# A change to a kernel

A Trainium2 kernel in raw Bass. Each change is traced through the code before it is run; then its result is given, and at the end why.

## The inputs

The reference program's inputs, by name, type and shape:

~~~text
L0_attn_x: float32 [4, 2048, 256]
L0_attn_W_qkv: float32 [256, 768]
L0_attn_b_qkv: float32 [768]
L0_attn_A_qkv: float32 [256, 8]
L0_attn_B_qkv: float32 [8, 768]
L0_attn_W_proj: float32 [256, 256]
L0_attn_b_proj: float32 [256]
L0_attn_A_proj: float32 [256, 8]
L0_attn_B_proj: float32 [8, 256]
L0_ffn_attn_mask: bool [1024, 1024]
L0_ffn_Wg: float32 [256, 16]
L0_ffn_Wq: float32 [16, 256, 64]
L0_ffn_bq: float32 [16, 64]
L0_ffn_Wkv: float32 [16, 256, 128]
L0_ffn_bkv: float32 [16, 128]
L0_ffn_Wo: float32 [16, 64, 256]
L0_ffn_bo: float32 [256]
L0_ffn_ln_g: float32 [256]
L0_ffn_ln_b: float32 [256]
L1_attn_Wqkv: float32 [768, 256]
L1_attn_bqkv: float32 [768]
L1_attn_Wout: float32 [256, 256]
L1_attn_bout: float32 [256]
L1_attn_proj: float32 [16, 16, 64]
L1_ffn_Wg: float32 [256, 16]
L1_ffn_bg: float32 [16]
L1_ffn_W1: float32 [16, 256, 1024]
L1_ffn_b1: float32 [16, 1024]
L1_ffn_W2: float32 [16, 1024, 256]
L1_ffn_b2: float32 [16, 256]
~~~

## The kernel

This version passes the check below. Parts that the changes do not touch are left out, as marked.

~~~python
from contextlib import ExitStack
import concourse.bass as bass
from concourse import mybir
F32 = mybir.dt.float32
BF16 = mybir.dt.bfloat16
I32 = mybir.dt.int32
ALU = mybir.AluOpType
ACT = mybir.ActivationFunctionType
AX = mybir.AxisListType.X
P = 128
B, N, C = 4, 2048, 256
TOK = B * N
H, D = 16, 16
CH = C // P
SUP = 512
TS = SUP // P
NS = TOK // SUP
HG = 4
NG = H // HG
HW = 32
KB = N // P
PARTS = 3
QROWS = (0, 0, 0, 1, 1, 2)
KROWS = (0, 1, 2, 0, 1, 0)
SR = 16 * len(QROWS)
SRM = SR + PARTS
# ... lines 27 to 32 stand in the diff
        self.sems = []
    def __enter__(self):
        return self
    def __exit__(self, *error):
# ... lines 37 to 40 left out
    def sb(self, name, shape, dt=F32):
        return self.ctx.enter_context(self.nc.sbuf_tensor(f"{self.tag}_{name}", list(shape), dt))
    def ps(self, name, shape, dt=F32):
        return self.ctx.enter_context(self.nc.psum_tensor(f"{self.tag}_{name}", list(shape), dt))
    def sem(self, name):
        self.sems.append(self.nc.alloc_semaphore(f"{self.tag}_{name}"))
        return self.sems[-1]
    def pool_dma_sem(self, name):
        return self.nc.alloc_semaphore(f"{self.tag}_{name}")
    def block(self):
        return self.ctx.enter_context(self.nc.Block())
def wait_alone(eng, semaphore, value):
    eng.wait_ge(semaphore, value)
    eng.nop(nofuse=True)
def identity(nc, pool, tile, ready):
    pool.memset(tile[:, :], 0.0).then_inc(ready, 1)
    pool.wait_ge(ready, 1)
    pool.affine_select(out=tile[:, :], in_=tile[:, :], compare_op=ALU.not_equal, fill=1.0, base=0,
                       pattern=[[-1, P]], channel_multiplier=1).then_inc(ready, 1)
def stage_qkv(nc, x, w, w_bias, a_t, b_up, q_parts, k_parts, v_rows):
    with Core(nc, "qkv") as m:
# ... lines 62 to 70 left out
        full = m.sb("full", [P, 2, SUP])
        rest = m.sb("rest", [P, 2, SUP])
        part = m.sb("part", [P, 4, PARTS, SUP], BF16)
# ... lines 74 to 78 left out
        const_in = m.sem("const_in")
        x_in = [m.pool_dma_sem(f"x_in{par}") for par in range(2)]
# ... lines 81 to 95 left out
        block = m.block()
        @block.sync
        def _(sp):
# ... lines 99 to 104 left out
            with sp.Fori(0, NS // 2) as i:
                for par in range(2):
                    t = 2 * i + par
                    for r in range(4):
                        dst = (q_parts if r < 2 else k_parts)[:, (r % 2) * P:(r % 2 + 1) * P, bass.ds(t * SUP, SUP)]
# ... lines 110 to 112 left out
                    dst = v_rows[bass.ds(t * SUP, SUP), :].rearrange("(j p) n -> p j n", p=P)
# ... lines 114 to 118 left out
        def _(pool):
            identity(nc, pool, ident, ident_ready)
            pool.memset(vout[:, :, :, :, D:HW], 0.0).then_inc(ones_set, 1)
            pool.wait_ge(ones_set, 1)
            pool.memset(vout[:, :, :, :, D:D + 1], 1.0).then_inc(ones_set, 1)
            for par in range(2):
                pool.dma_start(xin[:, par], x[par * SUP:(par + 1) * SUP, :].rearrange("(j p) c -> p j c", p=P)).then_inc(x_in[par], 16)
            with pool.Fori(1, NS // 2) as i:
                for par in range(2):
                    pool.wait_ge(xt_made, CH * (2 * i + par - 1))
                    rows = bass.ds((2 * i + par) * SUP, SUP)
                    pool.dma_start(xin[:, par], x[rows, :].rearrange("(j p) c -> p j c", p=P)).then_inc(x_in[par], 16)
        @block.tensor
        def _(pe):
# ... lines 133 to 174 left out
        def _(act):
            with act.Fori(0, NS // 2) as i:
                for par in range(2):
                    t = 2 * i + par
                    act.wait_ge(xt_made, CH * t + 1)
                    act.activation(xt[:, par, 0], pt[:, 0], ACT.Copy).then_inc(xt_read_a, 1)
                    for r in range(4):
                        act.wait_ge(qk_made, 4 * t + r + 1)
                        act.wait_ge(low_made, (4 * t + r - 1) if r >= 2 else 4 * t)
                        act.wait_ge(qk_out[r], 16 * t)
                        act.activation(full[:, r % 2], pq[:, r % 2], ACT.Identity, bias=bias_col[:, r:r + 1])
                        act.activation(part[:, r, 0], pq[:, r % 2], ACT.Identity,
                                       bias=bias_col[:, r:r + 1]).then_inc(qk_read, 1)
# ... lines 188 to 224 left out
def stage_attention(nc, q_parts, k_parts, v_rows, m_rows, ctx_out):
    with Core(nc, "att") as m:
# ... lines 227 to 267 left out
        PN, PK = N // NP, KB // NP
# ... lines 269 to 273 left out
        block = m.block()
# ... lines 275 to 453 left out
        def _(act):
# ... lines 455 to 474 left out
        def _(dve):
# ... lines 476 to 491 left out
            def step(n, k, one=True, two=True):
                if k < LAST_PIECES:
                    if one:
                        reduce(n + 1, k + AHEAD)
                        if k == LAST_PIECES - 1:
                            split(n + 1)
                elif two:
                    reduce(n + 2, k - LAST_PIECES)
                if k == LAST_PIECES + 1 and one:
                    dve.wait_ge(turned, n + 2)
                    if not (isinstance(n, int) and n == -1):
                        dve.wait_ge(m_stored, 16 * (n + 1))
                    dve.tensor_copy(mt[:, :], sm[0:PARTS * 16, 0, 0, 0:P // 2].bitcast(BF16)).then_inc(turn_read, 1)
# ... lines 505 to 516 left out
def stage_close(nc, tag, ctx_in, x, w, bias, x_out, xt_out, lora=None, gain=None, router=None, delta=0.0):
    with Core(nc, tag) as m:
        LNS = 3 if gain else 1
        RING = 4
        LAG = min(LNS + 2, RING)
# ... lines 522 to 538 left out
        xo_t = m.sb("xo_t", [P, 2, CH, SUP])
        tp = m.ps("tp", [P, 2, SUP])
        ta = m.ps("ta", [P, CH, SUP])
        OUT = 1 if router else 2
        to = m.ps("to", [P, OUT, SUP])
        py = m.ps("py", [P, 2, 2, C])
        if lora:
# ... lines 546 to 550 left out
        if gain:
            x1 = m.sb("x1", [P, RING, TS, C])
            s1 = m.sb("s1", [P, RING, TS, C])
# ... lines 554 to 563 stand in the diff
        lora_made = m.sem("lora_made")
        w_merged = m.sem("w_merged")
        c_in = [m.sem(f"c_in{par}") for par in range(2)]
        x_in = [m.sem(f"x_in{r}") for r in range(RING)]
# ... lines 568 to 583 left out
        gained = m.sem("gained")
        summed = m.sem("summed")
        xo_turned = m.sem("xo_turned")
# ... lines 587 to 596 stand in the diff
            with eng.Fori(1, NS // RING) as i:
                for r in range(RING):
                    step(RING * i + r, r)
            for t in range(NS, NS + LAG + (1 if router else 0)):
                step(t, t % RING)
        def live(u):
            return not isinstance(u, int) or 0 <= u < NS
        def wait(eng, semaphore, value):
            if not isinstance(value, int) or value > 0:
                eng.wait_ge(semaphore, value)
        @block.sync
        def _(sp):
            loads = [(w_in[:, :, :], w.rearrange("(c p) n -> p c n", p=P)), (bias_all[:, :], bias.partition_broadcast(P))]
            if lora:
                loads += [(at[:, :], lora[0]), (bu[:, :], lora[1])]
# ... lines 612 to 618 stand in the diff
                if live(t):
                    b, c = t // CPG, t % CPG
                    src = ctx_in[bass.ds(b * NG * P, NG * P), bass.ds(c * SUP, SUP)].rearrange("(g p) n -> p g n", p=P)
                    if not isinstance(t, int) or t > 1:
                        wait_alone(sp, turned, TS * (t - 1))
                    sp.dma_start(cin[:, r % 2], src).then_inc(c_in[r % 2], 16)
                    if not isinstance(t, int):
                        wait_alone(sp, z_made, 2 * (t - 3))
                    src = x[bass.ds(t * SUP, SUP), :]
                    sp.dma_start(xin[:, r], src.rearrange("(j p) c -> p j c", p=P)).then_inc(x_in[r], 16)
                u, ru = t - LAG, (r - LAG) % RING
                if live(u):
# ... lines 631 to 636 stand in the diff
        @block.gpsimd
        def _(pool):
            identity(nc, pool, ident, ident_ready)
            pool.wait_ge(ident_ready, 2)
# ... lines 641 to 646 stand in the diff
                    pool.tensor_tensor(xin[:, r], xin[:, r], bias_all[:, :].unsqueeze(1).to_broadcast([P, TS, C]),
                                       ALU.add).then_inc(x_biased, 1)
                u, ru = t - 3, (r - 3) % RING
                if gain and live(u):
                    pool.wait_ge(normed[1], TS * (u + 1))
                    pool.tensor_tensor(s1[:, ru], s1[:, ru], ln_g[:, :].unsqueeze(1).to_broadcast([P, TS, C]),
                                       ALU.mult).then_inc(scaled, 1)
# ... lines 654 to 660 stand in the diff
            pe.wait_ge(ident_ready, 2)
            if lora:
                for c in range(CH):
# ... lines 664 to 666 left out
            def turn_ctx(t, r, j):
                wait(pe, turn_read, TS * t + max(j - 1, 0))
# ... lines 669 to 671 left out
            def project(u, ru):
                pe.wait_ge(att_copied, CH * (u + 1))
                wait(pe, z_made, 2 * u)
                for j in range(TS):
                    for c in range(CH):
                        mm = pe.matmul(py[:, j // 2, j % 2], att_t[:, ru % 2, c, j * P:(j + 1) * P], wm[:, c],
# ... lines 678 to 680 left out
            def turn_att(t):
                pe.wait_ge(turn_read, TS * (t + 1))
                wait(pe, att_copied, CH * t)
# ... lines 684 to 687 left out
            def turn_out(u, ru):
                pe.wait_ge(normed[-1], TS * (u + 1))
                for c in range(CH):
                    wait(pe, xo_copied, CH * u + c + 1 - OUT if c or OUT == 1 else CH * u)
                    for j in range(TS):
                        mm = pe.transpose(to[:, c % OUT, j * P:(j + 1) * P], xo[:, ru, j, c * P:(c + 1) * P], ident[:, :])
                    mm.then_inc(xo_turned, 1)
            def route(u, ru):
                pe.wait_ge(xo_copied, CH * (u + 1))
# ... lines 697 to 704 stand in the diff
                    pe.wait_ge(c_in[r % 2], 16 * (t // 2 + 1))
                    turn_ctx(t, r, 0)
# ... lines 707 to 720 stand in the diff
            act.wait_ge(eps_set, 1)
            def deviation(q, u):
                act.wait_ge(mv_made[q], u + 1)
                act.activation(std[:, q], mv[:, q, :, 1], ACT.Sqrt, bias=eps[:, :]).then_inc(std_made[q], 1)
            def normalise(q, u, ru):
                src = (z, x1, s1)[q] if gain else z
                dst = (x1, s1, xo)[q] if gain else xo
                if q < LNS - 1:
                    wait(act, normed[-1], TS * (u + q - 2))
                else:
                    if not isinstance(u, int) or u >= RING:
                        act.wait_ge(xo_stored[ru], 16 * (u // RING))
                    wait(act, xo_turned, CH * (u + 1 + LNS - LAG))
                act.wait_ge(shift_made[q], u + 1)
                for j in range(TS):
                    act.activation(dst[:, ru, j], src[:, ru, j], ACT.Identity, bias=shift[:, q, j:j + 1],
                                   scale=rstd[:, q, j:j + 1]).then_inc(normed[q], 1)
            def copy_out(u, ru, c):
                if c == 0 and xt_out is not None:
                    if not isinstance(u, int) or u > 1:
                        act.wait_ge(xt_stored[ru % 2], 16 * (u // 2))
                if c == 0 and router:
                    wait(act, logit_made, u - 1)
                act.wait_ge(xo_turned, CH * u + c + 1)
                act.activation(xo_t[:, ru % 2, c], to[:, c % OUT], ACT.Copy).then_inc(xo_copied, 1)
            def step(t, r):
                u, ru = t - LAG, (r - LAG) % RING
                for q in reversed(range(1, LNS)):
# ... lines 749 to 760 stand in the diff
                    deviation(0, t - 2)
                    normalise(0, t - 2, (r - 2) % RING)
                if live(u) and xt_out is not None:
# ... lines 764 to 772 stand in the diff
                    act.wait_ge(xt_stored[par], 16 * (NS // 2))
        @block.vector
        def _(dve):
            if lora:
                dve.wait_ge(const_in, CONSTS)
                dve.wait_ge(lora_made, 1)
                for c in range(CH):
                    v = dve.scalar_tensor_tensor(out=wm[:, c], in0=py[:, c, 0], scalar=2.0, in1=w_in[:, c],
                                                 op0=ALU.mult, op1=ALU.add)
                v.then_inc(w_merged, 1)
            def moments(q, u, ru):
# ... lines 784 to 787 left out
                else:
                    dve.wait_ge(gained, u + 1)
                    dve.tensor_tensor(s1[:, ru], s1[:, ru], x1[:, ru], ALU.add).then_inc(summed, 1)
                    dve.wait_ge(summed, u + 1)
                src = (z, x1, s1)[q] if gain else z
# ... lines 793 to 795 left out
                wait(dve, std_made[q], u)
# ... lines 797 to 800 left out
            def scale(q, u):
                wait(dve, normed[q], TS * u)
                dve.wait_ge(std_made[q], u + 1)
                dve.reciprocal(rstd[:, q], std[:, q]).then_inc(rstd_made[q], 1)
                dve.wait_ge(rstd_made[q], u + 1)
                dve.scalar_tensor_tensor(out=shift[:, q], in0=mv[:, q, :, 0], scalar=-1.0, in1=rstd[:, q],
                                         op0=ALU.mult, op1=ALU.mult).then_inc(shift_made[q], 1)
            def divide(t, j):
# ... lines 809 to 812 left out
                if delta:
                    dve.tensor_scalar(den[:, j], d, delta, None, ALU.add).then_inc(den_made, 1)
                    dve.wait_ge(den_made, u + 1)
                    d = den[:, j]
                dve.reciprocal(rec[:, j], d).then_inc(rec_made, 1)
                dve.wait_ge(rec_made, u + 1)
                if j == 0:
                    wait(dve, att_turned, CH * t)
                dve.tensor_tensor(att[:, j].rearrange("p (h d) -> p h d", d=D), heads[:, :, 0:D],
                                  rec[:, j].unsqueeze(2).to_broadcast([P, H, D]), ALU.mult).then_inc(turn_read, 1)
            def join(u, ru):
                wait(dve, normed[0], TS * (u - 3))
                dve.wait_ge(x_biased, u + 1)
# ... lines 826 to 831 stand in the diff
                        part(q, t - 2 - q, *lane)
                norm(moments, 2, (r - 4) % RING)
                for j in (0, 1):
                    if live(t):
                        divide(t, j)
                norm(scale, 2)
                norm(moments, 1, (r - 3) % RING)
                for j in (2, 3):
                    if live(t):
                        divide(t, j)
                norm(scale, 1)
                norm(moments, 0, (r - 2) % RING)
# ... lines 844 to 851 stand in the diff
        RH = P // D
        ident = m.sb("ident", [P, P])
        v_bias = m.sb("v_bias", [P, C])
        bias_col = m.sb("bias_col", [P, 2 * CH])
        w = m.sb("w", [P, CH, 3 * C])
        bd = m.sb("bd", [P, CH, RH * MF])
# ... lines 858 to 864 left out
        kf = m.sb("kf", [P, TS, CH, RH * MF])
# ... lines 866 to 875 left out
        cleared = m.pool_dma_sem("cleared")
        const_in = m.sem("const_in")
# ... lines 878 to 893 left out
        block = m.block()
        QK = 2 * CH
        PJ = QK + 2 * E2
        CONSTS = 16 * (3 + H)
        def load(sp, t):
            sp.dma_start(xt[:, :, :], xt_in[:, bass.ds(t * SUP, SUP)].rearrange("(c p) n -> p c n", p=P)).then_inc(xt_in_sem, 16)
        def store(sp, t):
            b, c = t // CPG, t % CPG
            sp.wait_ge(ctx_read, TS * (t + 1))
            dst = ctx_out[bass.ds(b * NG * P, NG * P), bass.ds(c * SUP, SUP)]
            sp.dma_start(dst.rearrange("(g p) n -> p g n", p=P), ob[:, :, :]).then_inc(stored, 16)
        @block.sync
        def _(sp):
            sp.dma_start(w[:, :, :], w_t.rearrange("(c p) n -> p c n", p=P)).then_inc(const_in, 16)
            sp.dma_start(v_bias[:, :], bias[2 * C:3 * C].partition_broadcast(P)).then_inc(const_in, 16)
            sp.dma_start(bias_col[:, :], bias[0:2 * C].rearrange("(r p) -> p r", p=P),
                         allow_slow_non_contiguous=True).then_inc(const_in, 16)
            sp.wait_ge(zeroed, 1)
            for h in range(H):
                r, k = h // RH, h % RH
                sp.dma_start(bd[D * k:D * (k + 1), r, MF * k:MF * (k + 1)], proj[h]).then_inc(const_in, 16)
            load(sp, 0)
            with sp.Fori(1, NS) as t:
                sp.wait_ge(v_made, TS // 2 * t)
                load(sp, t)
                store(sp, t - 1)
            store(sp, NS - 1)
            sp.wait_ge(stored, 16 * NS)
        @block.gpsimd
        def _(pool):
# ... lines 924 to 929 left out
            pool.affine_select(out=mask[:, :], in_=mask[:, :], compare_op=ALU.is_ge, fill=0.0, base=0,
                               pattern=[[1, P]], channel_multiplier=-1).then_inc(zeroed, 1)
# ... lines 932 to 940 left out
            for k in range(4):
                dst = buf[k * TOK // 4:(k + 1) * TOK // 4, :].rearrange("(p j) c -> p (j c)", p=P)
# ... lines 943 to 946 left out
        def _(pe):
# ... lines 948 to 994 left out
            def delta(b, t, j):
# ... lines 996 to 1037 left out
        def _(act):
# ... lines 1039 to 1047 left out
            with act.Fori(0, NS) as t:
# ... lines 1049 to 1056 left out
                for j in range(TS):
# ... lines 1058 to 1060 left out
                    act.activation(ob[:, :, j * P:(j + 1) * P], oc[:, :, :], ACT.Copy).then_inc(ctx_read, 1)
        @block.vector
        def _(dve):
            dve.wait_ge(const_in, CONSTS)
# ... lines 1065 to 1067 left out
            def values(t, jj):
                dve.wait_ge(v_made, TS // 2 * t + jj + 1)
                src = pa[:, jj, 0:HG].rearrange("p k (s d) -> p (k s) d", d=D).rearrange("p (j h) d -> p j h d", h=H)
                dve.tensor_tensor(vv[:, 2 * jj:2 * jj + 2, :, 0:D], src, all_tiles, ALU.add).then_inc(v_read, 1)
            def masked(t, j, q):
# ... lines 1073 to 1075 left out
                for k in range(2):
                    part = slice(HG * k, HG * (k + 1))
                    dve.tensor_tensor(aw[:, q, part], pa[:, q, part], all_heads, ALU.mult).then_inc(aw_masked, 1)
            def advance(b, t, j):
# ... lines 1080 to 1082 left out
                for odd in range(2):
                    rows, cols = slice(MF * odd, MF * (odd + 1)), slice(HW * odd, HW * (odd + 1))
                    dve.tensor_tensor(state[rows, :, cols], pd[rows, :, cols], state[rows, :, cols],
                                      ALU.add).then_inc(state_made, 1)
            with dve.Fori(0, B) as b:
# ... lines 1088 to 1090 left out
                with dve.Fori(0, CPG) as s:
# ... lines 1092 to 1094 left out
                    for e in range(E2):
                        dve.wait_ge(pj_read, PJ * t + QK + e + 1)
                        for odd in range(2):
                            rows = slice(MF * odd, MF * (odd + 1))
# ... lines 1099 to 1101 left out
                    masked(t, 0, 1)
                    for j in range(TS):
                        if j + 1 < TS:
                            masked(t, j + 1, 0)
# ... lines 1106 to 1234 stand in the diff
        b1s = m.sb("b1s", [P, NE, FB])
        b2s = m.sb("b2s", [P, 2, C])
        xs = m.sb("xs", [P, 2, TS, C])
        w1s = m.sb("w1s", [P, 2, CH, FF])
        w2s = m.sb("w2s", [P, 2, FB, C])
        xt = m.sb("xt", [P, 2, CH, SUP])
        hid = m.sb("hid", [P, 2, FB, SUP])
        ys = m.sb("ys", [P, 2, TS, C])
        pt = m.ps("pt", [P, CH, SUP])
        ph = m.ps("ph", [P, 4, SUP])
        py = m.ps("py", [P, 2, 2, C])
        ident_ready = m.sem("ident_ready")
        const_in = m.sem("const_in")
        x_in = [m.sem(f"x_in{par}") for par in range(2)]
# ... lines 1249 to 1256 left out
        block = m.block()
        @block.sync
        def _(sp):
            def load(e, par):
                sp.dma_start(xs[:, par], buf[bass.ds(e * CAP, CAP), :].rearrange("(j p) c -> p j c", p=P)).then_inc(x_in[par], 16)
                for dst, src in ((w1s, w1), (w2s, w2)):
                    block_rows = src[bass.ds(e, 1)].rearrange("a (c p) n -> p (a c) n", p=P)
                    sp.dma_start(dst[:, par], block_rows).then_inc(w_in[par], 16)
                sp.dma_start(b2s[:, par], b2[bass.ds(e, 1), :].to_broadcast([P, C])).then_inc(w_in[par], 16)
            def store(e, par):
                sp.wait_ge(y_read, 2 * (e + 1))
                dst = y[bass.ds(e * CAP, CAP), :].rearrange("(j p) c -> p j c", p=P)
                sp.dma_start(dst, ys[:, par]).then_inc(stored[par], 16)
            sp.dma_start(b1s[:, :, :], b1_t).then_inc(const_in, 16)
# ... lines 1271 to 1281 left out
            for par in range(2):
                sp.wait_ge(stored[par], 16 * (NE // 2))
        @block.gpsimd
        def _(pool):
            identity(nc, pool, ident, ident_ready)
        @block.tensor
        def _(pe):
# ... lines 1289 to 1324 left out
        def _(act):
            act.wait_ge(const_in, 16)
            with act.Fori(0, NE // 2) as i:
                for par in range(2):
                    e = 2 * i + par
                    act.wait_ge(turned, CH * e + 1)
                    act.activation(xt[:, par, 0], pt[:, 0], ACT.Copy).then_inc(turn_read, 1)
                    act.wait_ge(turned, CH * e + 2)
                    act.activation(xt[:, par, 1], pt[:, 1], ACT.Copy).then_inc(turn_read, 1)
                    for f in range(0, FB, 2):
                        act.wait_ge(hid_made, FB * e + f + 1)
                        bias = b1s[:, bass.ds(e, 1), f:f + 1].rearrange("p a b -> p (a b)")
                        act.activation(hid[:, par, f], ph[:, f % 4], ACT.Relu, bias=bias).then_inc(hid_read[0], 1)
        @block.vector
        def _(dve):
            dve.wait_ge(const_in, 16)
            with dve.Fori(0, NE // 2) as i:
                for par in range(2):
                    e = 2 * i + par
                    for f in range(1, FB, 2):
                        dve.wait_ge(hid_made, FB * e + f + 1)
                        bias = b1s[:, bass.ds(e, 1), f:f + 1].rearrange("p a b -> p (a b)")
                        dve.tensor_scalar(hid[:, par, f], ph[:, f % 4], bias, 0.0, ALU.add, ALU.max).then_inc(hid_read[1], 1)
                    dve.wait_ge(stored[par], 16 * i)
                    dve.wait_ge(w_in[par], 48 * (i + 1))
                    for k in range(2):
                        dve.wait_ge(y_made, 2 * e + k + 1)
                        dve.tensor_tensor(ys[:, par, 2 * k:2 * k + 2], py[:, k], b2s[:, par].unsqueeze(1).to_broadcast([P, 2, C]),
                                          ALU.add).then_inc(y_read, 1)
def stage_combine(nc, x, y, slots, gates, out):
    with Core(nc, "comb") as m:
        RING = 4
        xs = m.sb("xs", [P, RING, TS, C])
# ... lines 1358 to 1366 left out
        x_in = [m.sem(f"x_in{r}") for r in range(RING)]
# ... lines 1368 to 1377 left out
        block = m.block()
        @block.sync
        def _(sp):
            def load(t, r):
                src = x[bass.ds(t * SUP, SUP), :]
                sp.dma_start(xs[:, r], src.rearrange("(j p) c -> p j c", p=P)).then_inc(x_in[r], 16)
            def store(t, r):
                sp.wait_ge(normed, TS * (t + 1))
                dst = out[bass.ds(t * SUP, SUP), :].rearrange("(j p) c -> p j c", p=P)
# ... lines 1387 to 1398 left out
        def _(pool):
            pool.memset(eps[:, :], LN_EPS).then_inc(eps_set, 1)
            for t in range(NS):
                r = t % RING
                pool.wait_ge(cleared, t + 1)
                for j in range(TS):
                    n = t * TS + j
                    pool.indirect_dma_start(ys[:, r, j], None, y, bass.IndirectOffsetOnAxis(ap=slots[:, n:n + 1], axis=0),
                                            bounds_check=TOK - 1, oob_is_err=False).then_inc(y_in[r], 16)
        @block.scalar
        def _(act):
# ... lines 1410 to 1430 left out
        def _(dve):
            def add(t, r):
# ... lines 1433 to 1449 left out
            def scale(t, r):
# ... lines 1451 to 1453 left out
                dve.reciprocal(rstd[:, r % 2], std[:, r % 2]).then_inc(rstd_made, 1)
                dve.wait_ge(rstd_made, t + 1)
                dve.scalar_tensor_tensor(out=shift[:, r % 2], in0=mv[:, r % 2, :, 0], scalar=-1.0, in1=rstd[:, r % 2],
                                         op0=ALU.mult, op1=ALU.mult).then_inc(shift_made, 1)
# ... lines 1458 to 1468 left out
def build(nc, a, out):
    def scratch(name, shape, dt=F32):
        return nc.dram_tensor(name, list(shape), dt, kind="Internal").ap()
    q_parts = scratch("q_parts", (PARTS, C, TOK), BF16)
    k_parts = scratch("k_parts", (PARTS, C, TOK), BF16)
    v_rows = scratch("v_rows", (TOK, H * HW))
# ... lines 1475 to 1477 left out
    x_1 = scratch("x_1", (TOK, C))
    x_1t = scratch("x_1t", (C, TOK))
    x_2 = scratch("x_2", (TOK, C))
    buf = scratch("buf", (TOK, C))
    y = scratch("y", (TOK, C))
    x_0 = a["L0_attn_x"].rearrange("b n c -> (b n) c")
    stage_qkv(nc, x_0, a["L0_attn_W_qkv"], a["L0_attn_b_qkv"], a["A_qkv_t"], a["L0_attn_B_qkv"], q_parts, k_parts, v_rows)
    stage_attention(nc, q_parts, k_parts, v_rows, m_rows, ctx_0)
    stage_close(nc, "close0", ctx_0, x_0, a["L0_attn_W_proj"], a["L0_attn_b_proj"], x_1, x_1t,
# ... lines 1487 to 1499 stand in the diff
    import numpy as _np
    import concourse.bacc as _bacc
    from concourse.bass_utils import run_bass_kernel_spmd as _run
# ... lines 1503 to 1507 left out
    a["b1_t"] = a.pop("L1_ffn_b1").reshape(NE, FB, P).transpose(2, 0, 1)
# ... lines 1509 to 1512 left out
    for k, v in a.items():
        arrays[k] = _np.ascontiguousarray(v)
        aps[k] = nc.dram_tensor(k, v.shape, mybir.dt.from_np(v.dtype), kind="ExternalInput").ap()
# ... lines 1516 to 1519 left out
~~~

## The check

Each version is built for the chip and then run in the instruction-level simulator with its race detector on. The run must end, and the outputs must be finite and agree with the reference within bounds. A version can fail by a data race, a semaphore race, a deadlock, NaN or inf, wrong values, a read of memory that it has not written, or a refusal by the build. The simulator fills memory that was never written with NaN and refuses most reads of bytes that still belong to an earlier tile. The race detector takes semaphore waits and drains, with what follows from them, as order. Queue order serves between TensorE's matmuls and transposes, except in the row-tile case below; on another engine it does not order a compute instruction's write after an earlier compute instruction's read, whatever the distance. It also counts as data races, when nothing orders them, two engines on one PSUM bank and 32-partition quadrant, reads included; two matmuls from different row tiles of one tiling mode into one bank and quadrant; and two Pool instructions in which different Q7 cores both read or both write the same 16 partitions, the cores being counted from each operand's start partition. A wait on an engine's compute instruction covers its earlier compute instructions. Most reads of SBUF or PSUM bytes last written under another tensor's name are refused, padding included.

## Change 1, to the kernel above

~~~diff
--- before.py
+++ after.py
@@ -27,6 +27,11 @@
 NC = B * NG * (N // SUP)
 CPG = N // SUP
 LN_EPS = 1e-5
+MF = 64
+NE, FF = 16, 1024
+CAP = -(-TOK // NE)
+NT = TOK // P
+FB = FF // P
 class Core:
     def __init__(self, nc, tag):
         self.nc, self.tag, self.ctx = nc, tag, ExitStack()
@@ -554,10 +559,28 @@
             ln_g = m.sb("ln_g", [P, C])
             ln_b = m.sb("ln_b", [P, C])
         if router:
-            w_g, logits = router
-            E = w_g.shape[1]
-            wg = m.sb("wg", [P, CH, E])
-            pl = m.ps("pl", [P, TS, E])
+            w_g, b_g, slots, gates, buf = router
+            SKIP = 2 * TOK
+            wg = m.sb("wg", [P, CH, NE])
+            bg = m.sb("bg", [P, NE])
+            e_id = m.sb("e_id", [P, NE], I32)
+            e_low = m.sb("e_low", [P, NE])
+            every = m.sb("every", [P, P], BF16)
+            before = m.sb("before", [P, P], BF16)
+            lg = m.sb("lg", [P, 2, TS, NE])
+            top = m.sb("top", [P, TS])
+            ex = m.sb("ex", [P, TS, NE])
+            cand = m.sb("cand", [P, TS, NE])
+            low = m.sb("low", [P, 2, TS])
+            hot = m.sb("hot", [P, 2, TS, NE])
+            hotb = m.sb("hotb", [P, 2, TS, NE], BF16)
+            run = m.sb("run", [P, 2, TS, NE])
+            place = m.sb("place", [P, TS, NE])
+            mine = m.sb("mine", [P, TS])
+            full = m.sb("full", [P, TS])
+            row = m.sb("row", [P, TS])
+            xs = m.sb("xs", [P, RING, TS, C])
+            pl = m.ps("pl", [P, 3, TS, NE])
         ident_ready = m.sem("ident_ready")
         eps_set = m.sem("eps_set")
         const_in = m.sem("const_in")
@@ -587,10 +610,22 @@
         xo_copied = m.sem("xo_copied")
         logit_made = m.sem("logit_made")
         logit_read = m.sem("logit_read")
+        const_set = m.sem("const_set")
+        run_set = m.sem("run_set")
+        chosen = m.sem("chosen")
+        placed = m.sem("placed")
+        shifted = m.sem("shifted")
+        ex_made = m.sem("ex_made")
+        hot_made = m.sem("hot_made")
+        counted = m.sem("counted")
+        count_read = m.sem("count_read")
+        slots_made = m.sem("slots_made")
+        xs_in = [m.sem(f"xs_in{r}") for r in range(RING)]
+        sent = [m.pool_dma_sem(f"sent{r}") for r in range(RING if router else 0)]
         xo_stored = [m.sem(f"xo_stored{r}") for r in range(RING)]
         xt_stored = [m.sem(f"xt_stored{par}") for par in range(2)]
         block = m.block()
-        CONSTS = 16 * (2 + (2 if lora else 0) + (2 if gain else 0) + (1 if router else 0))
+        CONSTS = 16 * (2 + (2 if lora else 0) + (2 if gain else 0) + (2 if router else 0))
         def steps(eng, step):
             for t in range(RING):
                 step(t, t)
@@ -612,7 +647,7 @@
             if gain:
                 loads += [(ln_g[:, :], gain[0].partition_broadcast(P)), (ln_b[:, :], gain[1].partition_broadcast(P))]
             if router:
-                loads += [(wg[:, :, :], w_g.rearrange("(c p) n -> p c n", p=P))]
+                loads += [(wg[:, :, :], w_g.rearrange("(c p) n -> p c n", p=P)), (bg[:, :], b_g.partition_broadcast(P))]
             for dst, src in loads:
                 sp.dma_start(dst, src).then_inc(const_in, 16)
             def step(t, r):
@@ -631,6 +666,13 @@
                     wait_alone(sp, normed[-1], TS * (u + 1))
                     dst = x_out[bass.ds(u * SUP, SUP), :].rearrange("(j p) c -> p j c", p=P)
                     sp.dma_start(dst, xo[:, ru]).then_inc(xo_stored[ru], 16)
+                v, rv = u - 1, (ru - 1) % RING
+                if router and live(v):
+                    sp.wait_ge(xo_stored[rv], 16 * (v // RING + 1))
+                    if not isinstance(v, int) or v >= RING:
+                        sp.wait_ge(sent[rv], 16 * TS * (v // RING))
+                    src = x_out[bass.ds(v * SUP, SUP), :].rearrange("(j p) c -> p j c", p=P)
+                    sp.dma_start(xs[:, rv], src).then_inc(xs_in[rv], 16)
             steps(sp, step)
             for r in range(RING):
                 sp.wait_ge(xo_stored[r], 16 * (NS // RING))
@@ -641,6 +683,14 @@
             pool.memset(eps[:, :], LN_EPS).then_inc(eps_set, 1)
             pool.wait_ge(eps_set, 1)
             pool.wait_ge(const_in, CONSTS)
+            if router:
+                pool.iota(e_id[:, :], pattern=[[1, NE]], base=-NE, channel_multiplier=0).then_inc(const_set, 1)
+                pool.wait_ge(const_set, 1)
+                pool.tensor_copy(e_low[:, :], e_id[:, :]).then_inc(const_set, 1)
+                pool.memset(every[:, :], 1.0).then_inc(const_set, 1)
+                pool.wait_ge(const_set, 3)
+                pool.affine_select(out=before[:, :], in_=every[:, :], compare_op=ALU.is_ge, fill=0.0, base=-1,
+                                   pattern=[[1, P]], channel_multiplier=-1).then_inc(const_set, 1)
             def step(t, r):
                 if live(t):
                     pool.wait_ge(x_in[r], 16 * (t // RING + 1))
@@ -654,7 +704,22 @@
                     pool.wait_ge(scaled, u + 1)
                     pool.tensor_tensor(s1[:, ru], s1[:, ru], ln_b[:, :].unsqueeze(1).to_broadcast([P, TS, C]),
                                        ALU.add).then_inc(gained, 1)
-            steps(pool, step)
+            if not router:
+                steps(pool, step)
+            else:
+                for t in range(NS + LAG + 1):
+                    step(t, t % RING)
+                    v = t - LAG - 1
+                    if live(v):
+                        pool.wait_ge(slots_made, v + 1)
+                        pool.wait_ge(xs_in[v % RING], 16 * (v // RING + 1))
+                        for j in range(TS):
+                            n = v * TS + j
+                            pool.indirect_dma_start(buf, bass.IndirectOffsetOnAxis(ap=slots[:, n:n + 1], axis=0),
+                                                    xs[:, v % RING, j], None, bounds_check=TOK - 1,
+                                                    oob_is_err=False).then_inc(sent[v % RING], 16)
+                for r in range(RING):
+                    pool.wait_ge(sent[r], 16 * TS * (NS // RING))
         @block.tensor
         def _(pe):
             pe.wait_ge(const_in, CONSTS)
@@ -697,8 +762,15 @@
                 wait(pe, logit_read, u)
                 for j in range(TS):
                     for c in range(CH):
-                        mm = pe.matmul(pl[:, j], xo_t[:, ru % 2, c, j * P:(j + 1) * P], wg[:, c], start=(c == 0), stop=(c == CH - 1))
+                        mm = pe.matmul(pl[:, 0, j], xo_t[:, ru % 2, c, j * P:(j + 1) * P], wg[:, c], start=(c == 0), stop=(c == CH - 1))
                 mm.then_inc(logit_made, 1)
+            def count(v, rv):
+                pe.wait_ge(hot_made, v + 1)
+                wait(pe, count_read, v)
+                for k, ones in enumerate((before, every)):
+                    mm = pe.matmul(pl[:, 1 + k].rearrange("p j e -> p (j e)"), ones[:, :],
+                                   hotb[:, rv % 2].rearrange("p j e -> p (j e)"), start=True, stop=True)
+                mm.then_inc(counted, 1)
             def step(t, r):
                 u, ru = t - LAG, (r - LAG) % RING
                 if live(t):
@@ -707,14 +779,20 @@
                     turn_ctx(t, r, 1)
                 if live(t - 1):
                     project(t - 1, (r - 1) % RING)
+                if router and live(u - 1):
+                    count(u - 1, (ru - 1) % RING)
+                if router and live(u):
+                    turn_out(u, ru)
                 if live(t):
                     turn_ctx(t, r, 2)
                     turn_ctx(t, r, 3)
                     turn_att(t)
-                if live(u):
+                if router and live(u):
+                    route(u, ru)
+                if not router and live(u):
                     turn_out(u, ru)
-                if router and live(u - 1):
-                    route(u - 1, (ru - 1) % RING)
+            if router:
+                pe.wait_ge(const_set, 4)
             steps(pe, step)
         @block.scalar
         def _(act):
@@ -749,12 +827,19 @@
                     if live(t - 2 - q):
                         deviation(q, t - 2 - q)
                         normalise(q, t - 2 - q, (r - 2 - q) % RING)
+                if router and live(u - 1):
+                    act.wait_ge(shifted, u)
+                    wait(act, slots_made, u - 1)
+                    act.activation(ex[:, :, :], lg[:, (ru - 1) % 2], ACT.Exp).then_inc(ex_made, 1)
+                if router and live(u):
+                    copy_out(u, ru, 0)
+                    copy_out(u, ru, 1)
                 if live(t):
                     wait(act, y_made, 2 * (t - 1))
                     for c in range(CH):
                         act.wait_ge(att_turned, CH * t + c + 1)
                         act.activation(att_t[:, r % 2, c], ta[:, c], ACT.Copy).then_inc(att_copied, 1)
-                if live(u):
+                if live(u) and not router:
                     copy_out(u, ru, 0)
                     copy_out(u, ru, 1)
                 if live(t - 2):
@@ -764,9 +849,6 @@
                     wait_alone(act, xo_copied, CH * (u + 1))
                     dst = xt_out[:, bass.ds(u * SUP, SUP)].rearrange("(c p) n -> p c n", p=P)
                     act.dma_start(dst, xo_t[:, ru % 2]).then_inc(xt_stored[ru % 2], 16)
-                if live(u - 1) and router:
-                    act.wait_ge(logit_made, u)
-                    act.activation(logits[:, bass.ds((u - 1) * TS, TS), :], pl[:, :, :], ACT.Copy).then_inc(logit_read, 1)
             steps(act, step)
             if xt_out is not None:
                 for par in range(2):
@@ -826,6 +908,52 @@
                 for k in range(2):
                     dve.wait_ge(y_made, 2 * u + k + 1)
                     dve.tensor_tensor(z[:, ru, 2 * k:2 * k + 2], py[:, k], xin[:, ru, 2 * k:2 * k + 2], ALU.add).then_inc(z_made, 1)
+            CHOOSE, PLACE = 5, TS + 6
+            def link(instruction, semaphore, value):
+                instruction.then_inc(semaphore, 1)
+                wait_alone(dve, semaphore, value)
+            def by_tile(a):
+                return a.unsqueeze(2).to_broadcast([P, TS, NE])
+            all_e = e_low[:, :].unsqueeze(1).to_broadcast([P, TS, NE]) if router else None
+            def choose(u, ru):
+                q = ru % 2
+                dve.wait_ge(logit_made, u + 1)
+                wait(dve, ex_made, u - 1)
+                dve.tensor_tensor(lg[:, q], pl[:, 0], bg[:, :].unsqueeze(1).to_broadcast([P, TS, NE]), ALU.add).then_inc(logit_read, 1)
+                dve.wait_ge(logit_read, u + 1)
+                link(dve.tensor_reduce(top[:, :], lg[:, q], AX, ALU.max), chosen, CHOOSE * u + 1)
+                dve.tensor_tensor(lg[:, q], lg[:, q], by_tile(top[:, :]), ALU.subtract).then_inc(shifted, 1)
+                dve.wait_ge(shifted, u + 1)
+                link(dve.scalar_tensor_tensor(out=cand[:, :, :], in0=lg[:, q], scalar=0.0, in1=all_e,
+                                              op0=ALU.is_equal, op1=ALU.mult), chosen, CHOOSE * u + 2)
+                link(dve.tensor_reduce(low[:, q], cand[:, :, :], AX, ALU.min), chosen, CHOOSE * u + 3)
+                link(dve.tensor_tensor(hot[:, q], all_e, by_tile(low[:, q]), ALU.is_equal), chosen, CHOOSE * u + 4)
+                dve.tensor_copy(hotb[:, q], hot[:, q]).then_inc(hot_made, 1)
+                dve.wait_ge(hot_made, u + 1)
+                link(dve.tensor_scalar(low[:, q], low[:, q], float(NE), float(CAP), ALU.add, ALU.mult), chosen, CHOOSE * u + 5)
+            def assign(v, rv):
+                q, here = rv % 2, bass.ds(v * TS, TS)
+                dve.wait_ge(counted, v + 1)
+                n = PLACE * v
+                for j in range(TS):
+                    dst = run[:, q, j + 1] if j + 1 < TS else run[:, 1 - q, 0]
+                    link(dve.tensor_tensor(dst, run[:, q, j], pl[:, 2, j], ALU.add), placed, n + j + 1)
+                n = n + TS
+                dve.tensor_tensor(place[:, :, :], run[:, q], pl[:, 1], ALU.add).then_inc(count_read, 1)
+                dve.wait_ge(count_read, v + 1)
+                link(dve.tensor_tensor(place[:, :, :], place[:, :, :], hot[:, q], ALU.mult), placed, n + 1)
+                link(dve.tensor_reduce(mine[:, :], place[:, :, :], AX, ALU.add), placed, n + 2)
+                link(dve.tensor_scalar(full[:, :], mine[:, :], float(CAP), float(SKIP), ALU.is_ge, ALU.mult), placed, n + 3)
+                link(dve.tensor_tensor(row[:, :], low[:, q], mine[:, :], ALU.add), placed, n + 4)
+                dve.wait_ge(ex_made, v + 1)
+                link(dve.tensor_reduce(top[:, :], ex[:, :, :], AX, ALU.add), placed, n + 5)
+                link(dve.reciprocal(gates[:, here], top[:, :]), placed, n + 6)
+                dve.tensor_tensor(slots[:, here], row[:, :], full[:, :], ALU.add).then_inc(slots_made, 1)
+            if router:
+                dve.wait_ge(const_in, CONSTS)
+                dve.wait_ge(const_set, 4)
+                dve.memset(run[:, 0, 0], 0.0).then_inc(run_set, 1)
+                dve.wait_ge(run_set, 1)
             def step(t, r):
                 def norm(part, q, *lane):
                     if q < LNS and live(t - 2 - q):
@@ -844,8 +972,12 @@
                 if live(t - 1):
                     join(t - 1, (r - 1) % RING)
                 norm(scale, 0)
+                u, ru = t - LAG, (r - LAG) % RING
+                if router and live(u - 1):
+                    assign(u - 1, (ru - 1) % RING)
+                if router and live(u):
+                    choose(u, ru)
             steps(dve, step)
-MF = 64
 def stage_linear(nc, xt_in, w_t, bias, proj, ctx_out, buf):
     with Core(nc, "lin") as m:
         E2 = H // 2
@@ -1106,129 +1238,6 @@
                         advance(b, t, j)
                         if j + 1 < TS:
                             masked(t, j + 1, 1)
-NE, FF = 16, 1024
-CAP = -(-TOK // NE)
-NT = TOK // P
-FB = FF // P
-def stage_route(nc, logits, bias, slots, gates):
-    with Core(nc, "route") as m:
-        SKIP = 2 * TOK
-        bg = m.sb("bg", [P, NE])
-        e_id = m.sb("e_id", [P, NE], I32)
-        e_low = m.sb("e_low", [P, NE])
-        ones = m.sb("ones", [P, NT])
-        lg = m.sb("lg", [P, NT, NE])
-        top = m.sb("top", [P, NT])
-        ex = m.sb("ex", [P, NT, NE])
-        cand = m.sb("cand", [P, NT, NE])
-        low = m.sb("low", [P, NT])
-        hot = m.sb("hot", [P, NT, NE])
-        hotb = m.sb("hotb", [P, NT, NE], BF16)
-        before = m.sb("before", [P, P], BF16)
-        every = m.sb("every", [P, P], BF16)
-        run = m.sb("run", [P, NT, NE])
-        place = m.sb("place", [P, NT])
-        full = m.sb("full", [P, NT])
-        row = m.sb("row", [P, NT])
-        pre = m.ps("pre", [P, NT, NE])
-        tot = m.ps("tot", [P, NT, NE])
-        bg_in = m.sem("bg_in")
-        const_set = m.sem("const_set")
-        link_sem = m.sem("link")
-        shifted = m.sem("shifted")
-        ex_made = m.sem("ex_made")
-        hot_made = m.sem("hot_made")
-        counted = m.sem("counted")
-        block = m.block()
-        @block.sync
-        def _(sp):
-            sp.dma_start(bg[:, :], bias.partition_broadcast(P)).then_inc(bg_in, 16)
-        @block.gpsimd
-        def _(pool):
-            pool.iota(e_id[:, :], pattern=[[1, NE]], base=-NE, channel_multiplier=0).then_inc(const_set, 1)
-            pool.wait_ge(const_set, 1)
-            pool.tensor_copy(e_low[:, :], e_id[:, :]).then_inc(const_set, 1)
-            pool.memset(ones[:, :], 1.0).then_inc(const_set, 1)
-            pool.memset(every[:, :], 1.0).then_inc(const_set, 1)
-            pool.wait_ge(const_set, 4)
-            pool.affine_select(out=before[:, :], in_=every[:, :], compare_op=ALU.is_ge, fill=0.0, base=-1,
-                               pattern=[[1, P]], channel_multiplier=-1).then_inc(const_set, 1)
-        @block.tensor
-        def _(pe):
-            pe.wait_ge(const_set, 5)
-            pe.wait_ge(hot_made, 1)
-            for k in range(2):
-                part = slice(k * NT // 2, (k + 1) * NT // 2)
-                moving = hotb[:, part].rearrange("p t e -> p (t e)")
-                pe.matmul(pre[:, part].rearrange("p t e -> p (t e)"), before[:, :], moving, start=True, stop=True)
-                mm = pe.matmul(tot[:, part].rearrange("p t e -> p (t e)"), every[:, :], moving, start=True, stop=True)
-            mm.then_inc(counted, 1)
-        @block.scalar
-        def _(act):
-            act.wait_ge(shifted, 1)
-            act.activation(ex[:, :, :], lg[:, :, :], ACT.Exp).then_inc(ex_made, 1)
-        @block.vector
-        def _(dve):
-            links = [0]
-            def link(instruction):
-                links[0] += 1
-                instruction.then_inc(link_sem, 1)
-                dve.wait_ge(link_sem, links[0])
-            def by_tile(a):
-                return a[:, :].unsqueeze(2).to_broadcast([P, NT, NE])
-            dve.wait_ge(bg_in, 16)
-            dve.wait_ge(const_set, 5)
-            link(dve.tensor_tensor(lg[:, :, :], logits[:, :, :], bg[:, :].unsqueeze(1).to_broadcast([P, NT, NE]), ALU.add))
-            link(dve.tensor_reduce(top[:, :], lg[:, :, :], AX, ALU.max))
-            dve.tensor_tensor(lg[:, :, :], lg[:, :, :], by_tile(top), ALU.subtract).then_inc(shifted, 1)
-            dve.wait_ge(shifted, 1)
-            link(dve.scalar_tensor_tensor(out=cand[:, :, :], in0=lg[:, :, :], scalar=0.0,
-                                          in1=e_low[:, :].unsqueeze(1).to_broadcast([P, NT, NE]),
-                                          op0=ALU.is_equal, op1=ALU.mult))
-            link(dve.tensor_reduce(low[:, :], cand[:, :, :], AX, ALU.min))
-            link(dve.tensor_tensor(hot[:, :, :], e_low[:, :].unsqueeze(1).to_broadcast([P, NT, NE]), by_tile(low), ALU.is_equal))
-            dve.tensor_copy(hotb[:, :, :], hot[:, :, :]).then_inc(hot_made, 1)
-            dve.wait_ge(ex_made, 1)
-            link(dve.tensor_reduce(top[:, :], ex[:, :, :], AX, ALU.add))
-            link(dve.reciprocal(gates[:, :], top[:, :]))
-            dve.wait_ge(counted, 1)
-            for e in range(NE):
-                v = dve.tensor_tensor_scan(run[:, :, e], ones[:, :], tot[:, :, e], 0.0, ALU.mult, ALU.add)
-            link(v)
-            link(dve.tensor_tensor(run[:, :, :], run[:, :, :], tot[:, :, :], ALU.subtract))
-            link(dve.tensor_tensor(run[:, :, :], run[:, :, :], pre[:, :, :], ALU.add))
-            link(dve.tensor_tensor(run[:, :, :], run[:, :, :], hot[:, :, :], ALU.mult))
-            link(dve.tensor_reduce(place[:, :], run[:, :, :], AX, ALU.add))
-            link(dve.tensor_scalar(full[:, :], place[:, :], float(CAP), float(SKIP), ALU.is_ge, ALU.mult))
-            link(dve.tensor_scalar(row[:, :], low[:, :], float(NE), float(CAP), ALU.add, ALU.mult))
-            link(dve.tensor_tensor(row[:, :], row[:, :], place[:, :], ALU.add))
-            link(dve.tensor_tensor(slots[:, :], row[:, :], full[:, :], ALU.add))
-def stage_dispatch(nc, x, slots, buf):
-    with Core(nc, "disp") as m:
-        RING = 4
-        xs = m.sb("xs", [P, RING, TS, C])
-        x_in = [m.sem(f"x_in{r}") for r in range(RING)]
-        sent = [m.pool_dma_sem(f"sent{r}") for r in range(RING)]
-        block = m.block()
-        @block.sync
-        def _(sp):
-            with sp.Fori(0, NS // RING) as i:
-                for r in range(RING):
-                    sp.wait_ge(sent[r], 16 * TS * i)
-                    src = x[bass.ds((RING * i + r) * SUP, SUP), :]
-                    sp.dma_start(xs[:, r], src.rearrange("(j p) c -> p j c", p=P)).then_inc(x_in[r], 16)
-        @block.gpsimd
-        def _(pool):
-            for t in range(NS):
-                r = t % RING
-                pool.wait_ge(x_in[r], 16 * (t // RING + 1))
-                for j in range(TS):
-                    n = t * TS + j
-                    pool.indirect_dma_start(buf, bass.IndirectOffsetOnAxis(ap=slots[:, n:n + 1], axis=0),
-                                            xs[:, r, j], None, bounds_check=TOK - 1,
-                                            oob_is_err=False).then_inc(sent[r], 16)
-            for r in range(RING):
-                pool.wait_ge(sent[r], 16 * TS * (NS // RING))
 def stage_experts(nc, buf, w1, b1_t, w2, b2, y):
     with Core(nc, "exp") as m:
         ident = m.sb("ident", [P, P])
@@ -1487,13 +1496,10 @@
                 lora=(a["A_proj_t"], a["L0_attn_B_proj"]), gain=(a["L0_ffn_ln_g"], a["L0_ffn_ln_b"]))
     stage_linear(nc, x_1t, a["Wqkv_t"], a["L1_attn_bqkv"], a["L1_attn_proj"], ctx_1, buf)
     with Core(nc, "moe") as m:
-        logits = m.sb("logits", [P, NT, NE])
         slots = m.sb("slots", [P, NT], mybir.dt.uint32)
         gates = m.sb("gates", [P, NT])
         stage_close(nc, "close1", ctx_1, x_1, a["Wout_t"], a["L1_attn_bout"], x_2, None,
-                    router=(a["L1_ffn_Wg"], logits), delta=1e-6)
-        stage_route(nc, logits, a["L1_ffn_bg"], slots, gates)
-        stage_dispatch(nc, x_2, slots, buf)
+                    router=(a["L1_ffn_Wg"], a["L1_ffn_bg"], slots, gates, buf), delta=1e-6)
         stage_experts(nc, buf, a["L1_ffn_W1"], a["b1_t"], a["L1_ffn_W2"], a["L1_ffn_b2"], y)
         stage_combine(nc, x_2, y, slots, gates, out.rearrange("b n c -> (b n) c"))
 def kernel(**inputs):
~~~

### Trace

1. The hunks in order.
- Constants `MF, NE, FF, CAP, NT, FB` move up: NE=16, CAP=512, NT=64.
- Router buffers join `stage_close`; PSUM `pl` grows to [P,3,TS,NE].
- New semaphores; `CONSTS` gains one DMA; `bg` load.
- SP: reload of `x_out` into `xs`; `xo_stored`, `sent`, `xs_in`.
- Pool: constants, `const_set`; scatter to `buf`, unrolled.
- PE: `route` into `pl[:,0]`, new `count` into `pl[:,1]`, `pl[:,2]`; reordered step.
- ACT: Exp into `ex`; `copy_out` earlier; logits copy removed.
- DVE: `choose`, `assign`.
- `stage_route` and `stage_dispatch` removed; the call changes.

2. Parameters for close1: no gain, no lora, so LNS=1, LAG=3, RING=4, OUT=1, NS=16, and t runs 0..19. `CONSTS` = 16·4 = 64 for the loads w_in, bias_all, wg, bg: four, matching. `const_set`: iota, copy, memset, select reach 4, and PE and DVE wait for 4.

3. PSUM. tp 2 banks, ta 2, to 1, py 2·2·256·4 = 4096 B = 2 banks, pl 3·4·16·4 = 768 B within 1 bank: 8 banks. All three planes of `pl` share one bank over 128 partitions. The Trainium skill, "PSUM — Partial Sum Buffer", states that two engines on one bank and quadrant collide even at disjoint columns. The accesses:
- route(u) writes, after `xo_copied >= 2(u+1)` and `logit_read >= u`.
- count(v) writes, after `hot_made >= v+1` and `count_read >= v`.
- choose(u) reads `pl[:,0]` after `logit_made >= u+1`.
- assign(v) reads `pl[:,2]`, `pl[:,1]` after `counted >= v+1`.

4. choose(u) against count(u): `hot_made` follows the read on DVE, and count(u) waits for it. assign(v) against count(v+1): `count_read >= v+1`, incremented by the last PSUM read. choose(u-1) against route(u): `logit_read >= u`. These three pairs are ordered.

5. Is route(u) ordered against assign(u-1)? Both fall in step t = u+3. First case t=4, u=1. PE runs count(0), turn_out(1), turn_ctx(4,2..3), turn_att(4), route(1). DVE runs divide(4,0..3), join(3), scale(0,2), assign(0), choose(1). For PE, assign(0)'s reads of `pl` wait on `counted >= 1` only, so they are not placed after route(1). route(1)'s waits: `logit_read >= 1` comes from choose(0) in DVE step 3, before assign(0). turn_att(4) waits `turn_read >= 20`, from divide(4,3), also before assign(0) in DVE order. `xo_copied >= 4` comes from ACT's copy_out(1).

6. Does ACT's chain to copy_out(1) include assign(0)? In ACT step 4, Exp(0) waits `shifted >= 1` (choose(0)); `wait(act, slots_made, u - 1)` with u=1 is value 0 and is skipped. In general it is `slots_made >= u-1`, which covers assign(u-2), not assign(u-1). copy_out(1) waits `logit_made >= 0` (skipped) and `xo_turned`. turn_out(1) waits `normed >= 8`, from normalise(0,1) in ACT step 3, behind scale of DVE step 3. None of this reaches assign(0). route's first lines are printed (696, then 762-764 in the diff) and hold no `count_read` wait. The bodies of `turn_ctx` and `turn_att` are partly left out (669-671, 684-687); they are unchanged and cannot name the new semaphores. So PE's writes to `pl[:,0,j]` for u=1 and DVE's reads of `pl[:,2,j]` and `pl[:,1]` for v=0 lie in one bank with no order either way. The same holds for every u up to 15: route(15) against assign(14) at t=18.

7. Accumulation flags. route uses `start=(c == 0)` per j with both c back to back, and count uses start=True, stop=True. A start clears bits, not data, so planes 1 and 2 keep their values when route(u) runs. Groups never interleave. Values stay right; the conflict of step 6 is one of bank access.

8. Deadlock, t=4. count(0) needs choose(0), which needs route(0) in PE step 3. route(0) needs copy_out(0,0..1), ACT step 3, placed before the att copies. With OUT=1, turn_out(0) c=1 waits `xo_copied >= 1`, given by copy_out(0,0) after `xo_turned >= 1`. ACT reaches it after its step 2, whose normalise(0,0) needs DVE step 2. assign(0) needs `ex_made >= 1`: Exp(0) heads ACT step 4 and needs only choose(0) plus ACT step 3, whose `shift_made` comes before choose(0). DVE's divide(4,2) needs PE's turn_ctx(4,2), behind turn_out(1), which needs copy_out(1,0), behind Exp(0): no dependence on assign(0). Tail: t=19 runs count(15), Exp(15), assign(15), scatter 15. No cycle appears.

9. Link counts. `chosen`: five links per choose, CHOOSE=5. `placed`: 4+6 = 10 = PLACE. Both agree.

10. DVE and ACT SBUF hazards.
- `lg[:,q]` rewritten by choose(u) after `ex_made >= u-1`, i.e. Exp(u-2), the same parity's reader.
- `ex` rewritten by Exp(v) after `slots_made >= v`, so assign(v-1) has read it.
- `hotb[:,q]` rewrite at u follows assign(u-1)'s `counted >= u`.
- `row`, `full`: read by the unlinked `slots` add of assign(v), rewritten in assign(v+1); choose(v+1)'s links lie between, and a wait covers earlier instructions.
- `run`: memset seeds [0,0]; j=0..2 fill [q,1..3], j=3 fills [1-q,0]. Its earlier reader in assign(v-1) is covered by `count_read`. Everything read was written.
- `low[:,q]` is read by the `hot` link before the rescale to (low+16)·512.

11. Arithmetic. `run[q,j]` holds totals before tile j; adding `pl[:,1]` (strict prefix, base=-1) gives the place; row = e·512 + place, plus SKIP when place ≥ 512. This equals the removed stage. `slots` uint32 output is as before; each DVE op takes at most one PSUM input.

12. DMA. The `xs` reload for v waits `xo_stored[rv] >= 16(v//4+1)`; the next store on that slot, u=v+4, is issued later on SP, so the value is unambiguous. `sent[rv] >= 64(v//4)`: v=4 needs 64, the four scatters of v=0. In the Fori at t=4, v=0 gives `sent >= 0`, `xo_stored[0] >= 16`. Pool waits `slots_made`, `xs_in`. Scatter v at pool step v+4 needs assign(v) of DVE step v+4, whose join(v+3) needs `x_biased` from an earlier pool step. `buf` was cleared in `stage_linear`; the stage exit (lines 37-40) is left out. The scatters of different `sent` slots all name `buf`, as the removed dispatch stage did, at unique rows by step 11.

13. Weighing. Space, counts, values and liveness close. The unordered pair of step 6, route(u) on TensorE against assign(u-1) on VectorE in the one bank of `pl`, exists on every schedule from t=4 on, since no wait links them. Register pressure in the enlarged Fori bodies is a lesser unknown that the printed lines do not decide. The forecast is a PSUM bank data race.

Verdict before the run: it fails with a data race (chance of passing: 6 in 100).

### Result

The version failed with a data race.

~~~text
PsumBankConflict: PSUM bank conflict (core 0): DVE READ(close1_pl) and the earlier PE WRITE(close1_pl) both use PSUM bank 7, partitions 0-31, and nothing orders them: the earlier instruction is PE instruction #17154 and engine DVE is only synchronized with PE instructions through #17146.
Prior Instruction I-8243 :  PE Matmult out=[dt.float32@close1_pl_set+48:[[192, 128], [1, 16]]] in=[dt.float32@close1_wg_set+16:[[32, 128], [1, 16]], dt.float32@close1_xo_t_set+1920:[[2048, 128], [1, 128]]] start_tensor_calc=False stop_tensor_calc=True tile_size=(128, 128) tile_position=(0, 0)  update:S[close1_logit_made]++1
Current Instruction I-9102 : DVE TensorTensor wait:S[close1_counted]>=R[DVE_tmp_9099] out=[dt.float32@close1_run_set+16:[[128, 128], [1, 16]]] in=[dt.float32@close1_run_set:[[128, 128], [1, 16]], dt.float32@close1_pl_set+128:[[192, 128], [1, 16]]] op=AluOpType.add  update:S[close1_placed]++1
~~~

## Trying a fix

Steps 5 and 6 found this: `pl` +48 is `route(1)`'s write to tile 3, PE #17154; +128 is `assign(0)`'s read of `pl[:, 2, 0]`, ordered only through #17146. `route(u)` must wait for `count_read >= u`; the PSUM is full, so separate banks are unavailable.

~~~diff
--- before.py
+++ after.py
@@ -760,5 +760,5 @@
             def route(u, ru):
                 pe.wait_ge(xo_copied, CH * (u + 1))
-                wait(pe, logit_read, u)
+                wait(pe, count_read, u)
                 for j in range(TS):
                     for c in range(CH):
~~~

`count_read` reaches u at the last PSUM read of `assign(u-1)`. VectorE runs `choose(u-1)` earlier, so the replaced `logit_read` wait is covered too. The new risk is deadlock: `assign(u-1)` needs `count(u-1)`, `turn_out(u)` and `turn_att(t)`, all before `route(u)` on TensorE, while `choose(u)` follows it. No cycle appears, and the other `pl` pairs were ordered. A later fault hidden by the early stop is the remaining doubt. Chance of passing: 88 in 100.

The patched version passed the check.

The run confirms that with this wait in `route` the bank conflict is gone and no deadlock or second fault shows; the patched version was not run on a chip. The patch cures the fault. It gives up the overlap of `route(u)` with the PSUM reads of `assign(u-1)`. "must wait" is too strong: `assign(u-1)` placed behind `choose(u)` would also be ordered. `count`'s own `count_read` wait is redundant, and was so before the patch: `choose(v)`, which raises `hot_made`, follows `assign(v-1)` on VectorE.

## Why change 1 failed

The deciding rule comes from the Trainium skill, "PSUM — Partial Sum Buffer": two engines that access one bank and quadrant at the same time collide, even at disjoint columns. Before the change `pl` held logits alone, so `logit_made` and `logit_read` sufficed.

On a chip an overlap raises `PSUM_COLLISION`, status 1004, and colliding reads mostly return wrong data, here expert counts (not run).

The trace in hindsight. Steps 3, 5 and 6 decided it: one bank, and no wait between route(u) and assign(u-1). The message fits their first case, t = 4.

Step 6 is false in "is value 0 and is skipped" and "(skipped)". At t = 4 the step lies inside `Fori`, so u is not an int; `wait` issues both waits, and 0 meets them at once. The finding stands.

Step 6 rested on the left-out parts of `turn_ctx` and `turn_att`, step 12 on the left-out stage exit. The kernel built, which settles step 13's register doubt. The first run stopped at the conflict; the patched version ran to the end with agreeing outputs, which bears out the conclusions of steps 8 and 11 with the new wait in place. The trace named no second fault, and none showed.

To carry over. For each PSUM bank and 32-partition quadrant, whichever tensors or planes lie in it, see that any two accesses by different engines are ordered, reads included, across neighbouring pipeline steps too. A semaphore pair per plane does not by itself order the bank.
